# A change to a kernel

A Trainium2 kernel in raw Bass. Each change is traced through the code before it is run; then its result is given, and at the end why.

## The inputs

From the reference program:

~~~python
kernel_name = 'mk_adaln_d1_jaxref_r2_8bb737'
~~~

The reference program's inputs, by name, type and shape:

~~~text
L0_attn_x: float32 [8, 1024, 512]
L0_attn_time_decay: float32 [512]
L0_attn_time_first: float32 [512]
L0_attn_time_mix_key: float32 [1, 1, 512]
L0_attn_time_mix_value: float32 [1, 1, 512]
L0_attn_time_mix_receptance: float32 [1, 1, 512]
L0_attn_Wk: float32 [512, 512]
L0_attn_Wv: float32 [512, 512]
L0_attn_Wr: float32 [512, 512]
L0_attn_Wo: float32 [512, 512]
L0_attn_bo: float32 [512]
L0_ffn_w_gate: float32 [1408, 512]
L0_ffn_w_up: float32 [1408, 512]
L0_ffn_w_down: float32 [512, 1408]
L0_c: float32 [8, 512]
L0_wmod: float32 [512, 3072]
~~~

## The kernel

This version passes the check below. Parts that the changes do not touch are left out, as marked.

~~~python
import numpy as np
import concourse.bass as bass
from concourse import mybir
from contextlib import ExitStack
B, S, H, I = 8, 1024, 512, 1408
P = 128
BLOCK = 16
TILES = B * S // P
SEQ = S // P
KC = H // P
IC = I // P
CH = 2 * P
HALF = I // 2
NB, NBH = H // BLOCK, HALF // BLOCK
PIECE = HALF // 2
MODS = 6
EPS = 1e-5
SX, SW = 16.0, 256.0
SQ = 32.0
# ... lines 20 to 23 left out
FIRST, LOOPED = 2, 7
def rwkv_swiglu_kernel(nc, x, time_decay, time_first, share_k, share_v, share_r, wk, wv, wr, wo, bo,
# ... lines 26 to 31 left out
    xt = x.rearrange("b (t p) h -> (b t p) h", p=P)
    ot = out.rearrange("b (t p) h -> (b t p) h", p=P)
    ctx = ExitStack()
    with ctx:
# ... lines 36 to 40 left out
        w_dn = sb("w_dn", [P, 2, IC, H], F16)
        w_pr = sb("w_pr", [P, 4, 2, KC, H], F16)
        tab = sb("tab", [P, 4, H], F32)
        a_mod = sb("a_mod", [P, 2, KC, B], F32)
# ... lines 45 to 47 left out
        id32 = sb("id32", [P, P], F32)
        id16 = sb("id16", [P, P], F16)
# ... lines 50 to 52 left out
        zcol = sb("zcol", [P, KC], F32)
        xa = sb("xa", [P, 2, H], F32)
        st1 = sb("st1", [P, 16], F32)
        hT = sb("hT", [P, 2, KC, P + 1], F32)
# ... lines 57 to 72 left out
        sq = sb("sq", [P, HALF], BF16)
# ... lines 74 to 76 left out
        h2 = sb("h2", [P, 2, HALF], F32)
        h2l = sb("h2l", [P, 2, 2, HALF], F16)
# ... lines 79 to 84 left out
        bank = [ctx.enter_context(nc.psum_tensor(f"bank{i}", [P, 512], F32)) for i in range(8)]
        bank16 = [b[:, :].bitcast(F16) for b in bank]
        ps_k, ps_v, ps_r, ps_o, ps_t = bank[4], bank[5], bank[0], bank[6], bank[7]
# ... lines 88 to 91 left out
        mod_t, mod_v = sem("mod_t"), sem("mod_v")
# ... lines 93 to 96 left out
        wg_s, wg_v, wg_p, wg_t = (sem(n) for n in ("wg_s", "wg_v", "wg_p", "wg_t"))
        wg_c = sem("wg_c")
        wd_in, wd_s, wd_v, wd_p, wd_t = (sem(n) for n in ("wd_in", "wd_s", "wd_v", "wd_p", "wd_t"))
        wd_c = sem("wd_c")
        xa_in = [sem(f"xa_in{n}") for n in range(2)]
# ... lines 102 to 105 left out
        ln1_v, ln1_p, ln1_s, ln1_t = (sem(n) for n in ("ln1_v", "ln1_p", "ln1_s", "ln1_t"))
        hT_s = sem("hT_s")
        mix_v = sem("mix_v")
# ... lines 109 to 114 left out
        o_t, o_v, o_p, o_s = sem("o_t"), sem("o_v"), sem("o_p"), sem("o_s")
# ... lines 116 to 119 left out
        h2_v = sem("h2_v")
        hq_v, hq_s, hq_p = sem("hq_v"), sem("hq_s"), sem("hq_p")
        ht_t, ht_s = sem("ht_t"), sem("ht_s")
# ... lines 123 to 127 left out
        def apart(eng):
            eng.wait_ge(const_p, 1)
        def reg(eng, value):
            if not isinstance(value, int):
                value = eng.to_reg(value)
                apart(eng)
            return value
        def nth(eng, s, turn, k=None):
            t, j = turn
            per = PER[s]
            value = t * (SEQ * per) + (j * per + (per if k is None else k))
            return reg(eng, value) if eng in (nc.gpsimd, nc.sync) else value
        def came(eng, turn, places):
            t, j = turn
            value = t * (SEQ // places * 16) + (j // places + 1) * 16
            return reg(eng, value) if eng in (nc.gpsimd, nc.sync) else value
        def past(turn):
            return not isinstance(turn[0], int) or turn[1] >= 0
        def count(s, turn, k):
            return turn[0] * (SEQ * PER[s]) + (turn[1] * PER[s] + k)
        def at_seq(seq):
            return slice(seq, seq + 1) if isinstance(seq, int) else bass.ds(seq, 1)
        def tile_of(tiles, turn):
            return tiles[rows_of(turn), :]
        def rows_of(turn):
            t, j = turn
            return slice(j * P, (j + 1) * P) if isinstance(t, int) else bass.ds(t * (SEQ * P) + j * P, P)
        def mod_of(seq):
# ... lines 156 to 175 stand in the diff
                    step((t, j))
            for j in range(FIRST + LOOPED * SEQ, TILES + 1):
                step((0, j))
        def quantise(eng, k, src, raw, sq, nb, slot, hi, lo, s, done, tmp=None, grid=None, ready=None):
            n = nb * BLOCK
            tmp, grid = tq[:, 0:n] if tmp is None else tmp, nq[:, 0:n] if grid is None else grid
            a, r = amax[:, slot, 0:nb], inv[:, slot, 0:nb]
            def cols(v):
                return v.rearrange("p (j b) -> p j b", b=nb)
            if k in (2, 3, 4, 6, 7):
                eng.wait_ge(s, done(k - 1))
            if k == 1:
                ins = nc.vector.tensor_reduce(a, raw, AX.X, ALU.max, apply_absolute_value=True)
            elif k == 2:
                ins = nc.vector.tensor_scalar(r, a, TIE / 6.0, TINY, ALU.mult, ALU.max)
            elif k == 3:
                ins = nc.vector.reciprocal(r, r)
            elif k == 4:
                ins = nc.vector.tensor_tensor(cols(src), raw.rearrange("p b j -> p j b"),
                                              r.unsqueeze(1).to_broadcast([P, BLOCK, nb]), ALU.mult)
            elif k == 5:
                ins = nc.vector.scalar_tensor_tensor(tmp, sq[:, 0:n], C0, src, ALU.add, ALU.add)
            elif k == 6:
                ins = nc.vector.scalar_tensor_tensor(grid, sq[:, 0:n], C0, tmp, ALU.add, ALU.subtract)
            else:
                if k == 7:
                    ready()
                part, scale = ((hi, shi), (lo, slo))[k - 7]
                ins = nc.vector.tensor_tensor(cols(part), cols(grid),
                                              scale[:, slot, 0:nb].unsqueeze(1).to_broadcast([P, BLOCK, nb]), ALU.mult)
            ins.then_inc(s, 1)
        def by_block(v, nb):
            return v.rearrange("p (j b) -> p b j", b=nb)
        def square(dst, src):
            return nc.scalar.activation(dst, src, ACT.Square, scale=CS_ROOT)
        def scale_parts(eng, nb, slot, factor, s, done):
            n_, h_, l_ = sneg[:, slot, 0:nb], shi[:, slot, 0:nb], slo[:, slot, 0:nb]
            nc.gpsimd.tensor_scalar(n_, amax[:, slot, 0:nb], -factor / 6.0, -factor * TINY, ALU.mult, ALU.min).then_inc(s, 1)
            eng.wait_ge(s, reg(eng, done(1)))
            nc.gpsimd.tensor_copy(h_, n_).then_inc(s, 1)
            eng.wait_ge(s, reg(eng, done(2)))
            nc.gpsimd.tensor_tensor(l_, n_, h_, ALU.subtract).then_inc(s, 1)
        def aggregate(eng, st, s, value):
            eng.wait_ge(s, reg(eng, value))
            nc.vector.bn_aggr(st[:, 6:8], st[:, 0:6]).then_inc(s, 1)
        def norm_factors(eng, st, s, done):
            nc.gpsimd.tensor_scalar(st[:, 8:9], st[:, 7:8], EPS, None, ALU.add).then_inc(s, 1)
            nc.gpsimd.tensor_scalar(st[:, 10:11], st[:, 6:7], -1.0, None, ALU.mult).then_inc(s, 1)
            eng.wait_ge(s, reg(eng, done(1)))
            nc.gpsimd.tensor_tensor(st[:, 9:10], st[:, 8:9], mhalf[:, :], ALU.pow).then_inc(s, 1)
            eng.wait_ge(s, reg(eng, done(3)))
            nc.gpsimd.tensor_tensor(st[:, 11:12], st[:, 9:10], st[:, 10:11], ALU.mult).then_inc(s, 1)
        stage = kin[:, :, :, :, :, :].rearrange("p a b c d e -> p (a b c d e)").bitcast(F32)
# ... lines 229 to 237 left out
        dn_tmp = x2_flat[:, 0:HALF]
        dn_grid, dn_sq = (x2_flat[:, n * H:(n + 1) * H].bitcast(t)[:, 0:HALF] for n, t in ((2, F16), (3, BF16)))
        SMALL = 6 + KC
        ROWS_DONE, MOD_DONE = 14, 22
        MOD_BANK = (0, 1, 2, 3, 6, 7)
# ... lines 243 to 253 left out
        def wg_done(g, m, k):
            return g[0] * 32 + (g[1] * 16 + (2 * (k - 1) + m + 1))
        def wd_done(r, m, k):
            return r * 16 + (2 * (k - 1) + m + 1)
        def row_tile(w, r):
            rows = slice(r * P, (r + 1) * P) if isinstance(r, int) else bass.ds(r * P, P)
            return w[rows, :]
        def gu_cols(m, half, r):
            cols = w_gu[:, :, :, m, :].rearrange("p k a (h j b) -> p (k a) h b j", h=2, b=NBH)
            return cols[:, :, half, slice(r * 4, r * 4 + 4) if isinstance(r, int) else bass.ds(r * 4, 4), :]
        def gu_psum(m, half):
            return bank16[4 + m][:, :].rearrange("p (t b h j) -> p t h b j", t=2 * KC, b=4, h=2)[:, :, half]
        with nc.Block() as block:
            @block.sync
            def _(sp):
                def step(g):
                    t, j = g
                    for m, w in enumerate((w_gate, w_up)):
                        if j >= 2:
                            sp.wait_ge(wg_v, reg(sp, wg_done((t, j - 2), m, 4)))
                        sp.dma_start(gu_src[2 * (j % 2) + m], row_tile(w, number(g))).then_inc(wg_in[2 * (j % 2) + m], 16)
                    if j < MODS:
                        if j >= 2:
                            sp.wait_ge(mod_t, j - 1)
                        sp.dma_start(wmod_tile[j % 2], wmod.rearrange("(k p) n -> p k n", p=P)[:, :, j * H:(j + 1) * H]
                                     ).then_inc(wmod_in[j % 2], 16)
                    r = mixer_row(g)
                    if r is None:
                        if j == UNROLLED - 1:
                            sp.wait_ge(mod_t, MODS)
                        return
                    for m, w in enumerate((wk, wv, wr, wo)):
                        sp.dma_start(x2[:, m, :], row_tile(w, r)).then_inc(pr_in[m], 16)
                    sp.dma_start(stage[:, slice(r * I, r * I + I) if isinstance(r, int) else bass.ds(r * I, I)],
# ... lines 288 to 293 stand in the diff
            @block.gpsimd
            def _(pool):
                for n, (t, v) in enumerate(((id32, 0.0), (id16, 0.0), (ones, 2.0 ** 6), (bo3, 0.0), (mhalf, -0.5),
                                            (zcol, 0.0))):
                    nc.gpsimd.memset(t[:, :], v).then_inc(const_p, 1)
                for n, t in enumerate((id32, id16)):
                    pool.wait_ge(const_p, n + 1)
                    nc.gpsimd.affine_select(out=t[:, :], in_=t[:, :], compare_op=ALU.not_equal, fill=1.0, base=0,
                                            pattern=[[-1, P]], channel_multiplier=1).then_inc(const_p, 1)
                def step(g):
                    for m in range(2):
# ... lines 305 to 314 stand in the diff
                    return v.rearrange("(k p) -> p k", p=P)
                for k in range(KC):
                    act.dma_start(cT[:, k, :], c.rearrange("b (k p) -> k p b", p=P)[k], allow_slow_non_contiguous=True).then_inc(small_in, 16)
                act.dma_start(decay[:, :], chan(time_decay), allow_slow_non_contiguous=True).then_inc(small_in, 16)
                act.dma_start(bonus[:, :], chan(time_first), allow_slow_non_contiguous=True).then_inc(small_in, 16)
                act.dma_start(hx[:, :], bo.rearrange("(a h) -> a h", a=1).to_broadcast([P, H])).then_inc(small_in, 16)
                for n, m in enumerate((share_k, share_v, share_r)):
                    act.dma_start(mixw[:, n, :], chan(m.rearrange("a b h -> (a b h)")), allow_slow_non_contiguous=True).then_inc(small_in, 16)
                def small_functions():
# ... lines 324 to 328 left out
                    nc.scalar.activation(decay[:, :], decay[:, :], ACT.Exp, scale=-1.0).then_inc(silu_s, 1)
                def columns(g):
                    for m in range(2):
                        act.wait_ge(wg_t, number(g) * 2 + (m + 1))
                        for half in range(2):
                            nc.scalar.copy(gu_cols(m, half, number(g)), gu_psum(m, half)).then_inc(wg_c, 1)
                def step(g):
                    t, j = g
                    for m in range(2):
                        act.wait_ge(wg_v, wg_done(g, m, 4))
                        square((sq, sqx)[m][:, 0:H], h2[:, m, 0:H]).then_inc(wg_s, 1)
# ... lines 340 to 343 left out
                    r = mixer_row(g)
                    if r is not None:
                        for m in range(4):
                            act.wait_ge(pr_t, r * 4 + (m + 1))
                            nc.scalar.activation(w_pr[:, m, 0, :, bass.ds(r * P, P)],
                                                 bank[m][:, :].rearrange("p (k n) -> p k n", k=KC), ACT.Copy, scale=SW
# ... lines 350 to 365 stand in the diff
                def link(ins):
                    k[0] += 1
                    ins.then_inc(mod_v, 1)
                    dve.wait_ge(mod_v, k[0])
                def bias_parts():
                    dve.wait_ge(const_p, 8)
                    dve.wait_ge(small_in, 16 * SMALL)
                    link(nc.vector.tensor_scalar(hx[:, :], hx[:, :], SQ * SW / 2.0 ** 6, None, ALU.mult))
# ... lines 374 to 387 left out
                def modulation_ends():
# ... lines 389 to 396 left out
                    link(nc.vector.tensor_scalar(a_mod[:, :, :, :], bank[6][:, 0:2 * KC * B].rearrange("p (m k b) -> p m k b", m=2, k=KC),
                                                 SX, None, ALU.mult))
                def step(g):
                    t, j = g
                    for k in range(1, 9):
                        for m in range(2):
# ... lines 403 to 408 left out
                            quantise(dve, k, h2[:, m, 0:H], gu_src[2 * (j % 2) + m].rearrange("p (b j) -> p b j", b=NB),
                                     (sq, sqx)[m], NB, m, h2l[:, 0, m, 0:H], h2l[:, 1, m, 0:H], wg_v,
                                     lambda k: wg_done(g, m, k), *((None, None) if m == 0 else (gu_tmp, gu_grid)),
# ... lines 412 to 419 left out
                    if r is not None:
                        for m in range(4):
                            dve.wait_ge(pr_s, r * 4 + (m + 1))
                            nc.vector.scalar_tensor_tensor(
                                w_pr[:, m, 1, :, bass.ds(r * P, P)], bank[m][:, :].rearrange("p (k n) -> p k n", k=KC), SW,
# ... lines 425 to 439 stand in the diff
                    t, j = g
                    r = mixer_row(g)
                    if r is not None:
                        for m in range(4):
                            pe.wait_ge(pr_in[m], r * 16 + 16)
                            for k in range(KC):
                                last = nc.tensor.transpose(bank[m][:, k * P:(k + 1) * P], x2[:, m, k * P:(k + 1) * P], id32[:, :])
                            last.then_inc(pr_t, 1)
                    for m in range(2):
                        pe.wait_ge(wg_v, wg_done(g, m, 8))
                        if j > 0:
                            pe.wait_ge(wg_c, t * 8 + (4 * j - 2 + 2 * m))
                        for k in range(KC):
                            for a in range(2):
                                at = (2 * k + a) * P
                                last = nc.tensor.transpose(bank16[4 + m][:, at:at + P], h2l[:, a, m, k * P:(k + 1) * P], id16[:, :])
                        last.then_inc(wg_t, 1)
                    if j < MODS:
                        pe.wait_ge(silu_s, 1)
                        pe.wait_ge(wmod_in[j % 2], 16 * (j // 2 + 1))
                        for k in range(KC):
                            last = nc.tensor.matmul(bank[MOD_BANK[j]][0:B, :], cT[:, k, :], wmod_tile[j % 2][:, k, :],
                                                    start=(k == 0), stop=(k == KC - 1))
                        last.then_inc(mod_t, 1)
                    if j == MODS:
                        pe.wait_ge(mod_v, ROWS_DONE)
                        for n, m in enumerate((1, 0)):
                            for k in range(KC):
                                at = (n * KC + k) * B
                                last = nc.tensor.transpose(bank[6][:, at:at + B], modrow[m][:, k * P:(k + 1) * P], id32[0:B, 0:B])
                        last.then_inc(mod_t, 1)
                    if r is not None:
# ... lines 472 to 480 stand in the diff
                def step(g):
# ... lines 482 to 490 stand in the diff
                        sp.dma_start(x2[:, m[1] % 4, :], tile_of(xt, m)).then_inc(xr_in[m[1] % 4], 16)
                    if runs(later(g, 1)) and (j + 1) % SEQ == 0:
                        if past(g):
                            sp.wait_ge(o_v, nth(sp, o_v, g, 1))
                            sp.wait_ge(aff_p, nth(sp, aff_p, g))
                        sp.dma_start(tab[:, 0:3, :], mod_of(t + (j + 1) // SEQ)[:, 0:3, :].to_broadcast([P, 3, H])
                                     ).then_inc(tab_in, 16)
                    if runs(g) and j % SEQ == 0:
                        if past(o):
                            sp.wait_ge(fin_v, nth(sp, fin_v, o, 1))
                        sp.dma_start(tab[:, 3, :], mod_of(t + j // SEQ)[:, 3, :].to_broadcast([P, H])).then_inc(gb_in, 16)
                    if runs(o):
                        sp.wait_ge(fin_v, nth(sp, fin_v, o))
                        sp.dma_start(tile_of(ot, o), x2[:, o[1] % 4, :]).then_inc(stored[o[1] % 4], 16)
                each_step(sp, step)
                for s in stored:
                    sp.wait_ge(s, 16 * TILES // len(stored))
            @block.gpsimd
            def _(pool):
                def low_inputs(n, inputs):
                    cp, at = (n[1] // 2) % 2, (n[1] % 2) * P
                    for m in inputs:
                        pool.wait_ge(kinh_s, nth(pool, kinh_s, n, m + 1))
                        nc.gpsimd.tensor_tensor(kin[:, cp, m, 1, :, at:at + P], kin32[:, (n[1] + m) % 2],
                                                kin[:, cp, m, 0, :, at:at + P], ALU.subtract).then_inc(kinl_p, 1)
                def step(g):
# ... lines 517 to 524 left out
                    if runs(p):
                        oc = 2 * (p[1] % 2)
                        if past(later(p, -1)):
                            pool.wait_ge(wkv_v, nth(pool, wkv_v, later(p, -1), 9))
                        if past(later(p, -1)):
                            pool.wait_ge(cout_p, nth(pool, cout_p, later(p, -1)))
                        for n, s in enumerate((num, den)):
                            if p[1] % SEQ < 2:
                                nc.gpsimd.memset(s[:, :, 0:1], 0.0).then_inc(cin_p, 1)
                            else:
# ... lines 535 to 544 stand in the diff
                    if runs(g):
                        pool.wait_ge(hq_v, nth(pool, hq_v, g, 1))
                        scale_parts(pool, NBH, 0, SQ, hq_p, lambda k: count(hq_p, g, k))
                    n = later(g, 1)
                    if runs(n):
                        pool.wait_ge(o_v, nth(pool, o_v, n))
                        if past(later(n, -1)):
                            pool.wait_ge(o_s, nth(pool, o_s, later(n, -1)))
                        norm_factors(pool, st2, o_p, lambda k: count(o_p, n, k))
                    if runs(later(g, 4)):
                        low_inputs(later(g, 4), (2,))
                    if runs(n):
                        pool.wait_ge(o_s, nth(pool, o_s, n))
                        pool.wait_ge(tab_in, reg(pool, (t + (n[1] // SEQ + 1)) * 16))
# ... lines 559 to 561 left out
                    if runs(g):
                        pool.wait_ge(hq_v, nth(pool, hq_v, g, 9))
                        scale_parts(pool, NBH, 1, SQ, hq_p, lambda k: count(hq_p, g, 3 + k))
                    if runs(n):
                        pool.wait_ge(xq_v, nth(pool, xq_v, n, 1))
                        scale_parts(pool, NB, 2, SQ, xq_p, lambda k: count(xq_p, n, k))
                    p = later(g, 3)
                    if runs(p):
                        oc = 2 * (p[1] % 2)
                        pool.wait_ge(wkv_v, nth(pool, wkv_v, p, 5))
                        for n, s in enumerate((num, den)):
                            nc.gpsimd.tensor_copy(carry[:, n, oc:oc + 2].unsqueeze(2), s[:, :, CH:CH + 1]).then_inc(cout_p, 1)
                each_step(pool, step)
            @block.scalar
            def _(act):
                def high_inputs(n, inputs):
                    cp, at = (n[1] // 2) % 2, (n[1] % 2) * P
                    if past((n[0], 2 * (n[1] // 2) - 3)):
                        act.wait_ge(kvr_t, nth(act, kvr_t, (n[0], 2 * (n[1] // 2) - 3)))
                    for m in inputs:
                        act.wait_ge(mix_v, nth(act, mix_v, n, 1 + 4 * (m + 1)))
                        nc.scalar.copy(kin[:, cp, m, 0, :, at:at + P], kin32[:, (n[1] + m) % 2]).then_inc(kinh_s, 1)
                def silu(g, i):
                    act.wait_ge(gu_t, nth(act, gu_t, g, i + 1))
                    if i >= 2:
                        act.wait_ge(h2_v, nth(act, h2_v, g, i - 1))
                    nc.scalar.activation(sg[:, i % 2, :], bank[2 * (i % 2)][:, 0:PIECE], ACT.Silu,
                                         scale=1.0 / (SQ * SW)).then_inc(sg_s, 1)
                def square_half(g, m):
                    act.wait_ge(hq_v, nth(act, hq_v, g, 8 * m + 4))
                    square(sq[:, :], h2[:, m, :]).then_inc(hq_s, 1)
                def step(g):
                    t, j = g
                    n, p = later(g, 1), later(g, 2)
                    if runs(p):
                        cp, oc = (p[1] // 2) % 2, 2 * (p[1] % 2)
                        if past((t, 2 * (p[1] // 2) - 3)):
                            act.wait_ge(o_t, nth(act, o_t, (t, 2 * (p[1] // 2) - 3)))
                        act.wait_ge(wkv_v, nth(act, wkv_v, p))
                        nc.scalar.copy(rw[:, cp, 0, oc:oc + 2, :], th[:, :, :]).then_inc(rwh_s, 1)
                    if runs(g):
                        silu(g, 0)
                    if runs(later(g, 4)):
                        high_inputs(later(g, 4), (0, 1))
                    if runs(g):
# ... lines 607 to 615 stand in the diff
                    if runs(later(g, 4)):
                        high_inputs(later(g, 4), (2,))
                    if runs(n):
                        act.wait_ge(o_p, nth(act, o_p, n))
                        nc.scalar.activation(hx[:, :].rearrange("p (j b) -> p j b", b=NB),
                                             x2[:, n[1] % 4, :].rearrange("p (b j) -> p j b", b=NB), ACT.Identity,
                                             scale=st2[:, 9:10], bias=st2[:, 11:12]).then_inc(o_s, 1)
# ... lines 623 to 625 left out
                    if runs(p):
                        if past(later(p, -1)):
                            act.wait_ge(wkv_v, nth(act, wkv_v, later(p, -1)))
                        act.wait_ge(kvr_t, nth(act, kvr_t, p, 1))
                        nc.scalar.activation(ek[:, :, :], both(ps_k), ACT.Exp, scale=1.0 / (SX * SW)).then_inc(exp_s, 1)
                    if runs(g):
                        square_half(g, 1)
                    if runs(n):
                        act.wait_ge(xq_v, nth(act, xq_v, n, 4))
                        square(sqx[:, :], hx[:, :]).then_inc(xq_s, 1)
                    if runs(p):
                        if past(later(p, -1)):
                            act.wait_ge(rwl_p, nth(act, rwl_p, later(p, -1)))
                        act.wait_ge(kvr_t, nth(act, kvr_t, p, 3))
                        nc.scalar.activation(th[:, :, :], both(ps_r), ACT.Tanh, scale=0.5 / (SX * SW)).then_inc(exp_s, 1)
                    if runs(g):
                        if past(later(g, -1)):
                            act.wait_ge(dn_t, nth(act, dn_t, later(g, -1)))
                        for i in range(3):
                            act.wait_ge(ht_t, nth(act, ht_t, g, i + 1))
                            a, z = 8 * i, min(8 * i + 8, 2 * IC)
# ... lines 647 to 666 stand in the diff
                        nc.scalar.copy(xT[:, :, :, :].rearrange("p a k n -> p (a k n)"), bank16[7][:, :]).then_inc(xt_s, 1)
                each_step(act, step)
            @block.vector
            def _(dve):
                def step(g):
                    t, j = g
                    o = later(g, -1)
                    if runs(o):
                        dve.wait_ge(dn_t, nth(dve, dn_t, o))
                        dve.wait_ge(gb_in, (t + (o[1] // SEQ + 1)) * 16)
                        nc.vector.scalar_tensor_tensor(tq[:, 0:H], ps_o[:, :], 1.0 / (SQ * SW), tab[:, 3, :],
                                                       ALU.mult, ALU.mult).then_inc(fin_v, 1)
# ... lines 679 to 689 stand in the diff
                    if runs(n4):
                        mix(n4, (0, 1))
                    if runs(g):
                        gated(g, 0)
                    def q0(k):
                        quantise(dve, k, h2[:, 0, :], by_block(h2[:, 0, :], NBH), sq, NBH, 0, h2l[:, 0, 0, :], h2l[:, 1, 0, :],
                                 hq_v, lambda k: count(hq_v, g, k), ready=lambda: dve.wait_ge(hq_p, nth(dve, hq_p, g, 3)))
                    def q1(k):
                        quantise(dve, k, h2[:, 1, :], by_block(h2[:, 1, :], NBH), sq, NBH, 1, h2l[:, 0, 1, :], h2l[:, 1, 1, :],
                                 hq_v, lambda k: count(hq_v, g, 8 + k), ready=lambda: dve.wait_ge(hq_p, nth(dve, hq_p, g, 6)))
                    def qx(k):
                        quantise(dve, k, hx[:, :], by_block(hx[:, :], NB), sqx, NB, 2, hxl[:, 0, :], hxl[:, 1, :],
                                 xq_v, lambda k: count(xq_v, n, k), ready=lambda: dve.wait_ge(xq_p, nth(dve, xq_p, n)))
                    if runs(g):
                        gated(g, 1)
                        dve.wait_ge(h2_v, nth(dve, h2_v, g, 2))
# ... lines 706 to 708 left out
                    if runs(n):
                        dve.wait_ge(o_t, nth(dve, o_t, n))
                        dve.wait_ge(xr_in[n[1] % 4], came(dve, n, 4))
                        dve.wait_ge(tab_in, (t + (n[1] // SEQ + 1)) * 16)
                        nc.vector.scalar_tensor_tensor(tq[:, 0:H], ps_o[:, :], 1.0 / (SQ * SW), tab[:, 0, :],
                                                       ALU.mult, ALU.mult).then_inc(o_v, 1)
                    if runs(g):
                        q0(4)
                    if runs(n):
                        dve.wait_ge(o_v, nth(dve, o_v, n, 1))
                        nc.vector.tensor_tensor(x2[:, n[1] % 4, :], tq[:, 0:H], x2[:, n[1] % 4, :], ALU.add).then_inc(o_v, 1)
                        dve.wait_ge(o_v, nth(dve, o_v, n, 2))
                        if past(later(n, -1)):
                            dve.wait_ge(o_p, nth(dve, o_p, later(n, -1)))
                        nc.vector.bn_stats(st2[:, 0:6], x2[:, n[1] % 4, :]).then_inc(o_v, 1)
# ... lines 724 to 726 left out
                    if runs(g):
# ... lines 728 to 731 left out
                        if past(later(g, -1)):
                            dve.wait_ge(ht_t, nth(dve, ht_t, later(g, -1)))
# ... lines 734 to 736 left out
                        dve.wait_ge(h2_v, nth(dve, h2_v, g, 4))
# ... lines 738 to 779 left out
                def gated(g, i):
                    half, at = i // 2, (i % 2) * PIECE
                    dve.wait_ge(gu_t, nth(dve, gu_t, g, i + 1))
                    dve.wait_ge(sg_s, nth(dve, sg_s, g, i + 1))
                    nc.vector.scalar_tensor_tensor(h2[:, half, at:at + PIECE], bank[2 * (i % 2) + 1][:, 0:PIECE],
                                                   1.0 / (SQ * SW), sg[:, i % 2, :], ALU.mult, ALU.mult).then_inc(h2_v, 1)
                def mix(n, inputs):
                    q = n[1] % 2
                    now, before = hT[:, q, :, 1:P + 1], hT[:, q, :, 0:P]
                    if 0 in inputs:
                        dve.wait_ge(hT_s, nth(dve, hT_s, n))
                        nc.vector.tensor_tensor(diff[:, :, :], now, before, ALU.subtract).then_inc(mix_v, 1)
                        dve.wait_ge(mix_v, nth(dve, mix_v, n, 1))
                    for m in inputs:
                        before_two = (n[0], 3 * n[1] + m - 2)
                        if past(before_two):
                            dve.wait_ge(kinh_s, n[0] * (3 * SEQ) + (3 * n[1] + m - 1))
                            dve.wait_ge(kinl_p, n[0] * (3 * SEQ) + (3 * n[1] + m - 1))
                        for k in range(KC):
                            nc.vector.scalar_tensor_tensor(kin32[:, (n[1] + m) % 2, k, :], diff[:, k, :], mixw[:, m, k:k + 1],
                                                           before[:, k, :], ALU.mult, ALU.add).then_inc(mix_v, 1)
# ... lines 801 to 828 left out
            def _(pe):
                def products(out, left, right):
                    n = len(left)
                    for k in range(n):
                        for i, (a, b) in enumerate(((0, 0), (0, 1), (1, 0))):
                            last = nc.tensor.matmul(out, left[k][a], right[k][b], start=(k == 0 and i == 0),
                                                    stop=(k == n - 1 and i == 2))
                    return last
                def project(t, n):
                    cp, at = (n[1] // 2) % 2, (n[1] % 2) * P
# ... lines 839 to 844 left out
                    for k in range(KC):
                        for i, (a, b) in enumerate(((0, 0), (0, 1), (1, 0))):
                            last = nc.tensor.matmul(ps_o[:, :], rw[:, cp, a, k, at:at + P], w_pr[:, 3, b, k, :],
                                                    start=False, stop=(k == KC - 1 and i == 2))
                    last.then_inc(o_t, 1)
                def gate_and_up(g, i):
                    if i >= 2:
                        pe.wait_ge(sg_s, nth(pe, sg_s, g, i - 1))
                        pe.wait_ge(h2_v, nth(pe, h2_v, g, i - 1))
                    at = (i // 2) * HALF + (i % 2) * PIECE
                    for w in range(2):
                        last = products(bank[2 * (i % 2) + w][:, 0:PIECE],
                                        [[xT[:, a, k, :] for a in range(2)] for k in range(KC)],
                                        [[w_gu[:, k, a, w, at:at + PIECE] for a in range(2)] for k in range(KC)])
                    last.then_inc(gu_t, 1)
                def step(g):
                    t, j = g
                    n = later(g, 1)
                    if runs(g):
# ... lines 864 to 866 left out
                        if past(later(g, -1)):
# ... lines 868 to 876 left out
                    if runs(p):
                        cp, oc = (p[1] // 2) % 2, 2 * (p[1] % 2)
                        tile = (t, 2 * (p[1] // 2) + 1)
                        if past(later(p, -1)):
                            pe.wait_ge(exp_s, nth(pe, exp_s, later(p, -1)))
                        if past(later(p, -1)):
                            pe.wait_ge(wkv_v, nth(pe, wkv_v, later(p, -1), 1))
                        for m, dst in enumerate((ps_k, ps_v, ps_r)):
                            pe.wait_ge(kinh_s, nth(pe, kinh_s, tile, m + 1))
                            pe.wait_ge(kinl_p, nth(pe, kinl_p, tile, m + 1))
                            if m == 2 and runs(g):
                                pe.wait_ge(sg_s, nth(pe, sg_s, g, 3))
                            for u in range(2):
                                ch = (oc + u) * P
                                last = products(dst[:, u * CH:(u + 1) * CH],
# ... lines 892 to 915 stand in the diff
                            pe.wait_ge(hT_s, nth(pe, hT_s, q))
                        for a in range(2):
                            for k in range(KC):
                                at = (a * KC + k) * P
                                last = nc.tensor.transpose(bank16[7][:, at:at + P], hxl[:, a, k * P:(k + 1) * P], id16[:, :])
                        last.then_inc(xt_t, 1)
                    if runs(g):
                        down(g, 8, IC)
                def down(g, first, end):
                    for k in range(first, end):
                        if k % 4 == 0:
                            pe.wait_ge(ht_s, nth(pe, ht_s, g, k // 4 + 1))
                        for i, (a, b) in enumerate(((0, 0), (0, 1), (1, 0))):
                            last = nc.tensor.matmul(ps_o[:, :], h2T[:, 2 * k + a, :], w_dn[:, b, k, :],
                                                    start=(k == 0 and i == 0), stop=(k == IC - 1 and i == 2))
                    if end == IC:
                        last.then_inc(dn_t, 1)
# ... lines 933 to 956 left out
~~~

## The check

Each version is built for the chip and then run in the instruction-level simulator with its race detector on. The run must end, and the outputs must be finite and agree with the reference within bounds. A version can fail by a data race, a semaphore race, a deadlock, NaN or inf, wrong values, a read of memory that it has not written, or a refusal by the build. The simulator fills memory that was never written with NaN and refuses most reads of bytes that still belong to an earlier tile.

## Change 1, to the kernel above

~~~diff
--- before.py
+++ after.py
@@ -156,20 +156,59 @@
             return mod_dram[at_seq(seq)]
         def both(ps):
             return ps[:, :].rearrange("p (u n) -> p u n", u=2)
-        def transpose_h2(s):
+        def transpose_h2(s, part):
             rows = h2l[:, :, :, :].rearrange("p a h n -> p a (h n)")
-            for n in range(2 * IC):
+            for n in range(8 * part, min(8 * part + 8, 2 * IC)):
                 at, k, a = (n % 8) * P, n // 2, n % 2
-                last = nc.tensor.transpose(bank16[1 + n // 8][:, at:at + P], rows[:, a, k * P:(k + 1) * P], id16[:, :])
-                if n % 8 == 7 or n == 2 * IC - 1:
-                    last.then_inc(s, 1)
+                last = nc.tensor.transpose(bank16[1 + part][:, at:at + P], rows[:, a, k * P:(k + 1) * P], id16[:, :])
+            last.then_inc(s, 1)
         def runs(turn):
             t, j = turn
             return not isinstance(t, int) or 0 <= j < TILES
         def later(turn, n):
             return turn[0], turn[1] + n
+        def ln1_load(sp, n):
+            if past(later(n, -2)):
+                sp.wait_ge(ln1_t, nth(sp, ln1_t, later(n, -2)))
+            sp.dma_start(xa[:, n[1] % 2, :], tile_of(xt, n)).then_inc(xa_in[n[1] % 2], 16)
+        def ln1_stats(dve, n):
+            dve.wait_ge(xa_in[n[1] % 2], came(dve, n, 2))
+            if past(later(n, -1)):
+                dve.wait_ge(ln1_p, nth(dve, ln1_p, later(n, -1)))
+            nc.vector.bn_stats(st1[:, 0:6], xa[:, n[1] % 2, :]).then_inc(ln1_v, 1)
+            aggregate(dve, st1, ln1_v, count(ln1_v, n, 1))
+        def ln1_factors(pool, n):
+            pool.wait_ge(ln1_v, nth(pool, ln1_v, n))
+            if past(later(n, -1)):
+                pool.wait_ge(ln1_s, nth(pool, ln1_s, later(n, -1)))
+            norm_factors(pool, st1, ln1_p, lambda k: count(ln1_p, n, k))
+        def ln1_normal(act, n):
+            act.wait_ge(ln1_p, nth(act, ln1_p, n))
+            nc.scalar.activation(xa[:, n[1] % 2, :], xa[:, n[1] % 2, :], ACT.Identity, scale=st1[:, 9:10],
+                                 bias=st1[:, 11:12]).then_inc(ln1_s, 1)
+        def ln1_transpose(pe, n):
+            pe.wait_ge(ln1_s, nth(pe, ln1_s, n))
+            if past(later(n, -1)):
+                pe.wait_ge(hT_s, nth(pe, hT_s, later(n, -1)))
+            for k in range(KC):
+                last = nc.tensor.transpose(ps_t[:, k * P:(k + 1) * P], xa[:, n[1] % 2, k * P:(k + 1) * P], id32[:, :])
+            last.then_inc(ln1_t, 1)
+        def ln1_modulate(act, n):
+            c, seq = n[1] % 2, n[0] + n[1] // SEQ
+            if past(later(n, -2)):
+                act.wait_ge(mix_v, nth(act, mix_v, later(n, -2)))
+            if n[1] % SEQ == 0:
+                nc.scalar.copy(hT[:, c, :, 0:1], zcol[:, :].unsqueeze(2)).then_inc(hT_s, 1)
+            else:
+                act.wait_ge(hT_s, nth(act, hT_s, later(n, -1)))
+                nc.scalar.copy(hT[:, c, :, 0:1], hT[:, 1 - c, :, P:P + 1]).then_inc(hT_s, 1)
+            act.wait_ge(ln1_t, nth(act, ln1_t, n))
+            for k in range(KC):
+                nc.scalar.activation(hT[:, c, k, 1:P + 1], ps_t[:, k * P:(k + 1) * P], ACT.Identity,
+                                     scale=a_mod[:, 0, k, at_seq(seq)], bias=a_mod[:, 1, k, at_seq(seq)]
+                                     ).then_inc(hT_s, 1)
         def each_step(eng, step):
-            for j in range(-6, FIRST):
+            for j in range(-4, FIRST):
                 step((0, j))
             with eng.Fori(0, LOOPED) as t:
                 for j in range(FIRST, FIRST + SEQ):
@@ -288,6 +327,9 @@
                                  row_tile(w_down, r)).then_inc(wd_in, 16)
                     sp.wait_ge(pr_t, reg(sp, r * 4 + 4))
                 each_prep(sp, step)
+                sp.wait_ge(wg_v, wg_done((0, IC - 1), 1, 4))
+                for n in range(2):
+                    ln1_load(sp, (0, n))
                 sp.wait_ge(mod_v, MOD_DONE)
                 sp.dma_start(mod_dram, mod_last).then_inc(mod_out, 16)
                 sp.wait_ge(mod_out, 16)
@@ -305,10 +347,14 @@
                         pool.wait_ge(wg_v, reg(pool, wg_done(g, m, 1)))
                         scale_parts(pool, NB, m, SW, wg_p, lambda k: number(g) * 6 + (3 * m + k))
                 each_prep(pool, step)
-                with pool.Fori(0, KC) as r:
-                    for m in range(2):
-                        pool.wait_ge(wd_v, reg(pool, wd_done(r, m, 1)))
-                        scale_parts(pool, NBH, m, SW, wd_p, lambda k: r * 6 + (3 * m + k))
+                def down_scales(first, end):
+                    with pool.Fori(first, end) as r:
+                        for m in range(2):
+                            pool.wait_ge(wd_v, reg(pool, wd_done(r, m, 1)))
+                            scale_parts(pool, NBH, m, SW, wd_p, lambda k: r * 6 + (3 * m + k))
+                down_scales(0, KC // 2)
+                ln1_factors(pool, (0, 0))
+                down_scales(KC // 2, KC)
             @block.scalar
             def _(act):
                 def chan(v):
@@ -350,16 +396,22 @@
                                                  ).then_inc(pr_s, 1)
                 each_prep(act, step)
                 columns((0, IC - 1))
-                with act.Fori(0, KC) as r:
-                    for m in range(2):
-                        act.wait_ge(wd_v, wd_done(r, m, 4))
-                        square((sq[:, :], dn_sq)[m], h2[:, m, :]).then_inc(wd_s, 1)
-                    for n in range(3):
-                        act.wait_ge(wd_t, r * 3 + (n + 1))
-                        a, z = 4 * n, min(4 * n + 4, IC)
-                        nc.scalar.copy(w_dn[:, :, a:z, bass.ds(r * P, P)].rearrange("p a i n -> p i a n"),
-                                       bank16[1 + n][:, 0:2 * (z - a) * P].rearrange("p (i a n) -> p i a n", a=2, n=P)
-                                       ).then_inc(wd_c, 1)
+                def down_columns(first, end):
+                    with act.Fori(first, end) as r:
+                        for m in range(2):
+                            act.wait_ge(wd_v, wd_done(r, m, 4))
+                            square((sq[:, :], dn_sq)[m], h2[:, m, :]).then_inc(wd_s, 1)
+                        for n in range(3):
+                            act.wait_ge(wd_t, r * 3 + (n + 1))
+                            a, z = 4 * n, min(4 * n + 4, IC)
+                            nc.scalar.copy(w_dn[:, :, a:z, bass.ds(r * P, P)].rearrange("p a i n -> p i a n"),
+                                           bank16[1 + n][:, 0:2 * (z - a) * P].rearrange("p (i a n) -> p i a n", a=2, n=P)
+                                           ).then_inc(wd_c, 1)
+                down_columns(0, KC // 2)
+                ln1_normal(act, (0, 0))
+                act.wait_ge(mod_v, MOD_DONE + 1)
+                ln1_modulate(act, (0, 0))
+                down_columns(KC // 2, KC)
             @block.vector
             def _(dve):
                 k = [0]
@@ -425,15 +477,19 @@
                                 w_pr[:, m, 0, :, bass.ds(r * P, P)], ALU.mult, ALU.subtract).then_inc(pr_v, 1)
                 each_prep(dve, step)
                 dve.wait_ge(wd_in, 16 * KC)
-                with dve.Fori(0, KC) as r:
-                    for k in range(1, 9):
-                        for m in range(2):
-                            if k == 5:
-                                dve.wait_ge(wd_s, r * 2 + (m + 1))
-                            quantise(dve, k, h2[:, m, :], stage[:, bass.ds(r * I, I)].rearrange("p (b m j) -> p m b j", b=NBH, m=2)[:, m],
-                                     (sq, dn_sq)[m], NBH, m, h2l[:, 0, m, :], h2l[:, 1, m, :], wd_v,
-                                     lambda k: wd_done(r, m, k), *((None, None) if m == 0 else (dn_tmp, dn_grid)),
-                                     lambda: dve.wait_ge(wd_p, r * 6 + (3 * m + 3)))
+                def quantise_down(first, end):
+                    with dve.Fori(first, end) as r:
+                        for k in range(1, 9):
+                            for m in range(2):
+                                if k == 5:
+                                    dve.wait_ge(wd_s, r * 2 + (m + 1))
+                                quantise(dve, k, h2[:, m, :], stage[:, bass.ds(r * I, I)].rearrange("p (b m j) -> p m b j", b=NBH, m=2)[:, m],
+                                         (sq, dn_sq)[m], NBH, m, h2l[:, 0, m, :], h2l[:, 1, m, :], wd_v,
+                                         lambda k: wd_done(r, m, k), *((None, None) if m == 0 else (dn_tmp, dn_grid)),
+                                         lambda: dve.wait_ge(wd_p, r * 6 + (3 * m + 3)))
+                quantise_down(0, KC // 2)
+                ln1_stats(dve, (0, 0))
+                quantise_down(KC // 2, KC)
             @block.tensor
             def _(pe):
                 def step(g):
@@ -472,9 +528,14 @@
                         pe.wait_ge(pr_v, r * 4 + 4)
                 pe.wait_ge(const_p, 8)
                 each_prep(pe, step)
-                with pe.Fori(0, KC) as r:
-                    pe.wait_ge(wd_v, wd_done(r, 1, 8))
-                    transpose_h2(wd_t)
+                def transpose_down(first, end):
+                    with pe.Fori(first, end) as r:
+                        pe.wait_ge(wd_v, wd_done(r, 1, 8))
+                        for part in range(3):
+                            transpose_h2(wd_t, part)
+                transpose_down(0, KC // 2)
+                ln1_transpose(pe, (0, 0))
+                transpose_down(KC // 2, KC)
         with nc.Block() as block:
             @block.sync
             def _(sp):
@@ -482,9 +543,7 @@
                     t, j = g
                     n, m, o = later(g, 6), later(g, 2), later(g, -1)
                     if runs(n):
-                        if past(later(n, -2)):
-                            sp.wait_ge(ln1_t, nth(sp, ln1_t, later(n, -2)))
-                        sp.dma_start(xa[:, n[1] % 2, :], tile_of(xt, n)).then_inc(xa_in[n[1] % 2], 16)
+                        ln1_load(sp, n)
                     if runs(m):
                         if past(later(m, -4)):
                             sp.wait_ge(stored[m[1] % 4], came(sp, later(m, -4), 4))
@@ -535,10 +594,7 @@
                                 nc.gpsimd.tensor_copy(s[:, :, 0:1], carry[:, n, oc:oc + 2].unsqueeze(2)).then_inc(cin_p, 1)
                     n = later(g, 5)
                     if runs(n):
-                        pool.wait_ge(ln1_v, nth(pool, ln1_v, n))
-                        if past(later(n, -1)):
-                            pool.wait_ge(ln1_s, nth(pool, ln1_s, later(n, -1)))
-                        norm_factors(pool, st1, ln1_p, lambda k: count(ln1_p, n, k))
+                        ln1_factors(pool, n)
                     n = later(g, 4)
                     if runs(n):
                         low_inputs(n, (0, 1))
@@ -607,9 +663,7 @@
                         silu(g, 1)
                     q = later(g, 5)
                     if runs(q):
-                        act.wait_ge(ln1_p, nth(act, ln1_p, q))
-                        nc.scalar.activation(xa[:, q[1] % 2, :], xa[:, q[1] % 2, :], ACT.Identity, scale=st1[:, 9:10],
-                                             bias=st1[:, 11:12]).then_inc(ln1_s, 1)
+                        ln1_normal(act, q)
                     if runs(g):
                         square_half(g, 0)
                         silu(g, 2)
@@ -647,20 +701,7 @@
                             nc.scalar.copy(h2T[:, a:z, :], bank16[1 + i][:, 0:(z - a) * P].rearrange("p (t n) -> p t n", n=P)
                                            ).then_inc(ht_s, 1)
                     if runs(q):
-                        c, seq = q[1] % 2, t + q[1] // SEQ
-                        if past(later(q, -2)):
-                            act.wait_ge(mix_v, nth(act, mix_v, later(q, -2)))
-                        if q[1] % SEQ == 0:
-                            nc.scalar.copy(hT[:, c, :, 0:1], zcol[:, :].unsqueeze(2)).then_inc(hT_s, 1)
-                        else:
-                            if past(later(q, -1)):
-                                act.wait_ge(hT_s, nth(act, hT_s, later(q, -1)))
-                            nc.scalar.copy(hT[:, c, :, 0:1], hT[:, 1 - c, :, P:P + 1]).then_inc(hT_s, 1)
-                        act.wait_ge(ln1_t, nth(act, ln1_t, q))
-                        for k in range(KC):
-                            nc.scalar.activation(hT[:, c, k, 1:P + 1], ps_t[:, k * P:(k + 1) * P], ACT.Identity,
-                                                 scale=a_mod[:, 0, k, at_seq(seq)], bias=a_mod[:, 1, k, at_seq(seq)]
-                                                 ).then_inc(hT_s, 1)
+                        ln1_modulate(act, q)
                     if runs(n):
                         act.wait_ge(gu_t, nth(act, gu_t, g))
                         act.wait_ge(xt_t, nth(act, xt_t, n))
@@ -679,11 +720,7 @@
                     n1, n4, n = later(g, 5), later(g, 4), later(g, 1)
                     p = later(g, 3)
                     if runs(n1):
-                        dve.wait_ge(xa_in[n1[1] % 2], came(dve, n1, 2))
-                        if past(later(n1, -1)):
-                            dve.wait_ge(ln1_p, nth(dve, ln1_p, later(n1, -1)))
-                        nc.vector.bn_stats(st1[:, 0:6], xa[:, n1[1] % 2, :]).then_inc(ln1_v, 1)
-                        aggregate(dve, st1, ln1_v, count(ln1_v, n1, 1))
+                        ln1_stats(dve, n1)
                     if runs(o):
                         dve.wait_ge(fin_v, nth(dve, fin_v, o, 1))
                         nc.vector.tensor_tensor(x2[:, o[1] % 4, :], tq[:, 0:H], x2[:, o[1] % 4, :], ALU.add).then_inc(fin_v, 1)
@@ -892,24 +929,27 @@
                                                 [[w_pr[:, m, a, k, ch:ch + P] for a in range(2)] for k in range(KC)],
                                                 [[kin[:, cp, m, a, k, :] for a in range(2)] for k in range(KC)])
                             last.then_inc(kvr_t, 1)
+                    if runs(g):
+                        pe.wait_ge(h2_v, nth(pe, h2_v, g, 3))
+                        pe.wait_ge(hq_v, nth(pe, hq_v, g, 8))
+                        transpose_h2(ht_t, 0)
                     q = later(g, 5)
                     if runs(q):
-                        pe.wait_ge(ln1_s, nth(pe, ln1_s, q))
                         if runs(g):
                             pe.wait_ge(xt_s, nth(pe, xt_s, g))
-                        if past(later(q, -1)):
-                            pe.wait_ge(hT_s, nth(pe, hT_s, later(q, -1)))
-                        for k in range(KC):
-                            last = nc.tensor.transpose(ps_t[:, k * P:(k + 1) * P], xa[:, q[1] % 2, k * P:(k + 1) * P], id32[:, :])
-                        last.then_inc(ln1_t, 1)
-                    if runs(g):
+                        ln1_transpose(pe, q)
+                    if runs(g):
+                        if runs(n):
+                            pe.wait_ge(o_v, nth(pe, o_v, n, 1))
+                        if not runs(p):
+                            down(g, 0, 4)
                         pe.wait_ge(sg_s, nth(pe, sg_s, g))
                         pe.wait_ge(hq_v, nth(pe, hq_v, g))
-                        transpose_h2(ht_t)
-                    if runs(g) and runs(n):
-                        pe.wait_ge(o_v, nth(pe, o_v, n, 1))
-                    if runs(g):
-                        down(g, 0, 8)
+                        transpose_h2(ht_t, 1)
+                        transpose_h2(ht_t, 2)
+                        if runs(p):
+                            down(g, 0, 4)
+                        down(g, 4, 8)
                     if runs(n):
                         pe.wait_ge(xq_v, nth(pe, xq_v, n))
                         if runs(q):
~~~

### Trace

Step 1. The diff, hunk by hunk.
- `transpose_h2(s, part)` does one part: part 0 is n 0..7, bank 1; part 1 is n 8..15, bank 2; part 2 is n 16..21, bank 3. Each part gives one increment.
- The ln1 helpers touch `xa`, `st1`, `hT`, bank 7 and `ln1_*`, `hT_s`, `xa_in`. `each_step` starts at -4 instead of -6.
- Sync preparation: a wait on `wg_v`, then loads of tiles 0 and 1.
- Pool, scalar, vector, tensor preparation: `Fori(0, 4)` becomes 0..2 and 2..4, with tile 0's ln1 between.
- Second block: helper calls replace bodies. The tensor step moves part 0 ahead of `ln1_transpose`, and `down(g, 0, 8)` splits into 0..4 and 4..8, with 0..4 ahead of parts 1 and 2 when p does not run.

Step 2. Do the dropped steps j=-6 and -5 lose work? `later(g, 6)` loaded tiles 0 and 1, and `later(g, 5)` did ln1 of tile 0. Other visible turns reach at most g+4, which is -1 at j=-5, so they did nothing. At j=-4 the load is tile 2, ln1 is tile 1 and mix is tile 0. All of tile 0's ln1 and both loads now stand in preparation, so nothing is missing or doubled.

Step 3. Counts across the boundary. In preparation, `ln1_v` gets 2 increments (bn_stats, bn_aggr), `ln1_p` 4, `ln1_s` 1, `ln1_t` 1 and `hT_s` 1+4=5. At j=-4 the sync engine waits for `ln1_t` of tile 0 before reusing `xa` slot 0. Pool waits for `ln1_s` of tile 0, vector for `ln1_p` of tile 0, and scalar for `hT_s` of tile 0 before copying column P. These are the values tile 0 leaves. Tile 1's load gives `xa_in[1]`=16, and `came` for (0,1) is (0+1)*16=16.

Step 4. Are the `xa` loads too early over preparation buffers? `wg_done((0, 10), 1, 4)` is 160+8=168. It is vector's k=4, m=1, the last read of raw `gu_src` in the last row. If `gu_src` overlaps `xa`, that wait closes it. The definitions of `gu_src`, `gu_tmp`, `gu_grid`, `modrow` and `wmod_tile` are left out, so an overlap of `gu_tmp` with `xa`, or of `modrow` with `hT`, cannot be judged. No printed line shows one.

Step 5. Does the preparation interleave deadlock? Vector runs rows 0 and 1, needing `wd_s` and `wd_p` for those rows, which scalar and Pool give before their ln1 parts. Then come `ln1_stats` (vector), `ln1_factors` (Pool), `ln1_normal` (scalar), `ln1_transpose` (tensor, after its rows 0 and 1) and `ln1_modulate` (scalar). Vector may start row 2 and stops at k=5 for `wd_s` 5, which scalar gives after `ln1_modulate`. No link runs backwards.

Step 6. Is rows 1 to 2 reuse still ordered? Tensor's row 2 needs `wd_v` at wd_done(2, 1, 8)=48. That needs vector's k=5, hence scalar's square for row 2, issued after scalar's copies of banks 1..3 for row 1. The scalar queue is strict FIFO, and the ln1 chain adds semaphore round trips between them. The square's own wait, `wd_v` at k=4, keeps `sq` from being overwritten before row 1's k=6 read. `h2l` follows the same chain through `wd_t`.

Step 7. Constants read earlier than before: `mhalf` by Pool, `zcol` by scalar. They used to sit behind the block's end. `mhalf` is memset number 5 of `const_p`; Pool itself only waited to 2. But vector's `dve.wait_ge(const_p, 8)` in `bias_parts` comes before its `wd_v` increments, and Pool waited on `wd_v` before `ln1_factors`. Scalar gets `zcol` through tensor's `pe.wait_ge(const_p, 8)` and `wg_t`. Both are closed by transitive order.

Step 8. `a_mod` by scalar: `act.wait_ge(mod_v, MOD_DONE + 1)` wants 23. Does `mod_v` reach 23? The `a_mod` write is the last `link` of `modulation_ends`, directly before `def step`. Sync uses 22 for `mod_last`. If `a_mod` is the link after that, it is 23. Lines 374 to 387 and 389 to 396 are left out, so the total cannot be formed. The printed lines fit 23 and do not contradict it. A total of 22 would be a hang.

Step 9. Bank 7 in preparation: `MOD_BANK[5]` is 7, the modulation output read by vector. `ln1_transpose` waits on `ln1_s`, behind `ln1_v`, behind vector's linked modulation work. The down transposes use banks 1..3 and scalar reads bank 7 after `ln1_t`. No collision appears.

Step 10. Is part 0 legal at `hq_v` 8? It covers k 0..3, columns 0..511, inside half 0 (704 columns). `q0` counts 1..8 and `q1` starts at 9, so 8 means both high and low pieces of half 0 are written. Bank 1 is up's output for i=0 and i=2. Its last reader is `gated(g, 2)`, `h2_v` number 3, and tensor waits for exactly that. Bank 0 is not touched, so `sg_s` is not needed.

Step 11. Parts 1 and 2 write banks 2 and 3. Bank 2 is silu i=3, covered by the full `sg_s`; bank 3 is `gated(g, 3)`, which precedes the second half's quantising, covered by the full `hq_v`. `ht_t` still rises three times in the order scalar copies.

Step 12. Does the new wait before `ln1_transpose` close a cycle? `q0(8)` needs `hq_p` 3, `hq_s` 1, and the previous tile's `ht_t`. Scalar's `square_half(g, 0)` stands after `ln1_normal(q)`, which needs only vector's first instructions and Pool. Scalar waits for `ln1_t` of q only after its three `ht_t` copies. `o_t` of n comes from a projection placed before the p block; its call is in left-out lines, but nothing between p and q holds it. No cycle is found.

Step 13. Early `down(g, 0, 4)` when p does not run: it waits `ht_s` 1. Scalar reaches that copy after `hq_v` 12 and `xq_v` 4 and the previous `dn_t`; none depends on parts 1 or 2. `start` fires only at k=0, `stop` at k=10, `dn_t` only with end==IC. `h2T` tiles 0..7 are part 0, and 4..8 waits `ht_s` 2. Bank 6 is guarded by `o_v` (n, 1), kept ahead. Transposes in between go to banks 2 and 3, so the open group keeps its has-written bits; the Trainium skill's PSUM page confines clearing to the bank written.

Step 14. The dropped `past` guard in `ln1_modulate` sits under n % 8 != 0, so n-1 is at least 0. In the vector code `k` becomes local to `quantise_down`, and `link` is not called afterwards. No new operand type appears.

Step 15. Weighing: no printed line yields a fault. The riskiest new access is scalar's read of `a_mod` inside preparation, closed by the wait for `MOD_DONE + 1`, with its count resting on left-out lines. Second is the `xa` and `hT` overlap with hidden preparation views, closed for `gu_src` by the `wg_v` 168 wait. The forecast is a pass.

Verdict before the run: it passes the check (chance of passing: 82 in 100).

### Result

The version passed the check.

## Why change 1 passed

A near version failed with a data race:

~~~text
RaceCondition: Single-core race (core 0)
READ(xa) without proper synchronization with prior op WRITE(xa) that updates xa_in0 to 32, but this READ only waited on xa_in0 >= 16. The prior op is SDMA packets on HWDGE queue of SP (qSPDynamicHW) engines 0,1,2,3,4,5,6,7,8,9,10,11,12,13,14,15 (#51 on engine 0).
Prior Instruction I-2675 :  SP DMACopy wait:S[ln1_t]>=1 out=[dt.float32@xa_set:[[1024, 128], [1, 512]]] in=[dt.float32@in_L0_attn_x_dram_set+131072:[[512, 128], [1, 512]]] queue=qSPDynamicHW mode=Copy oob_is_err=True cce_op=AluOpType.bypass single_packet=False ant_dge_precooked=True  update:S[xa_in0]+=16
[cut]
~~~

From that version to this one:

~~~diff
--- before.py
+++ after.py
@@ -209,5 +209,5 @@
                                      ).then_inc(hT_s, 1)
         def each_step(eng, step):
-            for j in range(-4 if eng is nc.sync else -5, FIRST):
+            for j in range(-4, FIRST):
                 step((0, j))
             with eng.Fori(0, LOOPED) as t:
~~~

The most fragile place is the hand-over of tile 0's first layer norm. Preparation now issues `ln1_load` for tiles 0 and 1 and runs stats, factors, normalise, transpose and modulate for tile 0. In the second block sync loads `later(g, 6)` and the other engines do `later(g, 5)`, so the loop must begin where sync takes tile 2 and the others take tile 1. `for j in range(-4, FIRST)` gives exactly that.

The near version started every engine except sync at -5. There `later(g, 5)` is tile 0 again, so its norm is repeated. Meanwhile sync starts at -4 and loads tile 2 into `xa` slot 0. The message shows that load: offset 131072 = 2*128*512, waiting only for `ln1_t` >= 1, which preparation's transpose already satisfies. It raises `xa_in0` to 32. The repeated reader waited for 16, the value of `came` for tile 0, so nothing holds the load off. The reader's name is cut; it is likely `bn_stats` in `ln1_stats`.

The deciding rule comes from code and message: the reload of a slot must be ordered after its last reader, here through the wait on `ln1_t`, and a second pass over tile 0 lies outside that count. With -4, tile 0 is read once and tile 2's reader waits for 32.

On a chip. No chip run of this version is shown, and a pass in the simulator leaves that open.

The trace in hindsight. The forecast was right. Step 2 decided it: "nothing is missing or doubled" is precisely what the near version breaks, and step 3's counts (2, 4, 1, 1, 5, and 16 for tile 1) recount correctly. The trace did not spell out that a start at -5 would double tile 0. Step 8 left open whether `mod_v` reaches 23; the run ended, so it does. Step 4 left possible overlaps of hidden preparation views with `xa` and `hT`; no race was reported in the simulator. Step 7 relied on the unprinted place where `bias_parts` is called, and step 12 on the unprinted call of the projection; the pass agrees with both.

To carry over. When a pipeline's first turns are moved into an earlier block, list for each engine the tile its first remaining turn handles, and check that no stage is repeated or skipped and that each buffer reload still waits for the last reader of its slot.
